# A change to a kernel

A Trainium2 kernel in raw Bass. Each change is traced through the code before it is run; then its result is given, and at the end why.

## The inputs

The reference program's inputs, by name, type and shape:

~~~text
x: float32 [1, 256, 256]
ctx_1024: float32 [1, 4096, 256]
fside_BxSxS2_0: float32 [1, 256, 4096]
mask_BxSxS2_ik1: int32 [1, 256, 4096]
mask_Bx1xS2_bf1: bool [1, 1, 4096]
L0_xattn_wq_k: float32 [256, 256]
L0_xattn_wq_b: float32 [256]
L0_xattn_wk_k: float32 [256, 256]
L0_xattn_wk_b: float32 [256]
L0_xattn_wv_k: float32 [256, 256]
L0_xattn_wv_b: float32 [256]
L0_xattn_wo_k: float32 [256, 256]
L0_xattn_wo_b: float32 [256]
L0_attn_Wq: float32 [256, 256]
L0_attn_Wk: float32 [256, 256]
L0_attn_Wv: float32 [256, 256]
L0_attn_Wo: float32 [256, 256]
L0_ffn_router_w: float32 [256, 8]
L0_ffn_router_b: float32 [8]
L0_ffn_expert_w: float32 [8, 256, 256]
L0_ffn_expert_b: float32 [8, 256]
L1_xattn_wq_kernel: float32 [256, 256]
L1_xattn_wq_bias: float32 [256]
L1_xattn_wk_kernel: float32 [256, 256]
L1_xattn_wk_bias: float32 [256]
L1_xattn_wv_kernel: float32 [256, 256]
L1_xattn_wv_bias: float32 [256]
L1_xattn_wo_kernel: float32 [256, 256]
L1_xattn_wo_bias: float32 [256]
L1_attn_g: float32 [1, 1, 256]
L1_attn_b: float32 [1, 1, 256]
L1_attn_w_qkv: float32 [256, 3072]
L1_attn_w_out: float32 [1024, 256]
L1_attn_b_out: float32 [256]
L1_ffn_Wg: float32 [8, 256]
L1_ffn_W1: float32 [8, 512, 256]
L1_ffn_W2: float32 [8, 256, 512]
L1_ffn_W3: float32 [8, 512, 256]
L2_xattn_Wk: float32 [256, 256]
L2_xattn_bk: float32 [256]
L2_xattn_Wv: float32 [256, 256]
L2_xattn_bv: float32 [256]
L2_xattn_Wq: float32 [256, 256]
L2_xattn_bq: float32 [256]
L2_xattn_Wo: float32 [256, 256]
L2_xattn_bo: float32 [256]
L2_attn_W1: float32 [256, 256]
L2_attn_b1: float32 [256]
L2_attn_W2: float32 [256, 256]
L2_attn_b2: float32 [256]
L2_attn_W3: float32 [256, 256]
L2_attn_b3: float32 [256]
L2_attn_W4: float32 [256, 256]
L2_attn_b4: float32 [256]
L2_ffn_Wg: float32 [8, 256, 256]
L2_ffn_Wu: float32 [8, 256, 256]
L2_ffn_Wd: float32 [8, 256, 256]
L2_ffn_Wr: float32 [256, 8]
L2_ffn_temperature: float32 [1]
L3_xattn_Wq: float32 [256, 256]
L3_xattn_bq: float32 [256]
L3_xattn_Wk: float32 [256, 256]
L3_xattn_bk: float32 [256]
L3_xattn_Wv: float32 [256, 256]
L3_xattn_bv: float32 [256]
L3_xattn_Wo: float32 [256, 256]
L3_xattn_bo: float32 [256]
L3_attn_gamma: float32 [256]
L3_attn_beta: float32 [256]
L3_attn_Wg: float32 [256, 256]
L3_attn_bg: float32 [256]
L3_attn_Wc: float32 [256, 256]
L3_attn_bc: float32 [256]
L3_ffn_w1: float32 [256, 1024]
L3_ffn_b1: float32 [1024]
L3_ffn_w2: float32 [1024, 256]
L3_ffn_b2: float32 [256]
~~~

## The kernel

This version passes the check below. Parts that the changes do not touch are left out, as marked.

~~~python
import math
from contextlib import ExitStack
import concourse.bass as bass
from concourse import mybir
F32 = mybir.dt.float32
BF16 = mybir.dt.bfloat16
F16 = mybir.dt.float16
I32 = mybir.dt.int32
U32 = mybir.dt.uint32
U8 = mybir.dt.uint8
ALU = mybir.AluOpType
ACT = mybir.ActivationFunctionType
# ... lines 13 to 20 left out
H = 16
HD = D // H
# ... lines 23 to 37 left out
HALVES = 2
HROWS = P // HALVES
HKEYS = KEYS // HALVES
R_MAX = 2 * HD
R_MASK = R_MAX + 3
R_LOW = R_MASK + 1
R_ALL = R_LOW + HD
HIGH, LOW = 0, 1
K_PIECES = [(half, part, half * HROWS + row) for part, row in ((HIGH, 0), (HIGH, HD), (LOW, R_LOW)) for half in range(HALVES)]
Q_PIECES = [(slice(0, 2 * HD), half * HROWS) for half in range(HALVES)] + \
           [(slice(0, HD), half * HROWS + R_LOW) for half in range(HALVES)]
# ... lines 49 to 63 left out
half_rows = lambda half: slice(half * HROWS, half * HROWS + R_ALL)
# ... lines 65 to 67 left out
def chunk_keys(j):
    n = NCHUNK // HALVES
    return (j + j // n) % HALVES, j % n * CHUNK
# ... lines 71 to 106 left out
        self.S = S
# ... lines 108 to 145 left out
def norm_dve(c, dve, S, src, dst, n=0):
# ... lines 147 to 157 left out
def norm_pool(c, pool, S, n=0):
# ... lines 159 to 181 left out
class Operands:
# ... lines 183 to 186 left out
        self.S = Sems(c.nc, ctx, "ops")
    def load_piece(self, eng, l, h, piece):
        u = h % UNROLL
        if piece < len(K_PIECES):
            half, part, at = K_PIECES[piece]
            eng.dma_start(self.kop[at:at + HD, u, :],
                          self.c.kparts[l, part, HD * h:HD * (h + 1), half * HKEYS:(half + 1) * HKEYS])\
# ... lines 194 to 204 left out
    def load_q(self, eng, sem, heads, pieces):
        for rows, at in pieces:
            eng.dma_start(self.c.qop[at:at + rows.stop - rows.start, heads, :], self.c.qparts[rows, heads, :])\
               .then_inc(sem, 16)
class QueryParts:
    def __init__(self, c, l, qp):
        self.c, self.l, self.qp = c, l, qp
    def half(self, tile, mt):
# ... lines 213 to 220 left out
    def high(self, act, S, banks):
        c = self.c
        for mt in range(CT):
            act.wait_ge(S("q_psum"), mt + 1)
            act.activation(self.half(self.qp[:, HIGH, :], mt), c.ps[:, banks[mt], 0:NT], ACT.Identity,
                           bias=c.bq[:, self.l, mt:mt + 1]).then_inc(S("q_part0"), 1)
    def low(self, dve, S, banks):
        c = self.c
        for mt in range(CT):
            dve.wait_ge(S("q_part0"), mt + 1)
            dve.scalar_tensor_tensor(out=self.half(self.qp[:, LOW, :], mt), in0=c.ps[:, banks[mt], 0:NT],
                                     scalar=c.bq[:, self.l, mt:mt + 1],
                                     in1=self.half(self.qp[:, HIGH, :], mt),
                                     op0=ALU.add, op1=ALU.subtract).then_inc(S("q_part1"), 1)
    def clear_blind(self, dve, S, banks, whole, sighted):
        for mt in range(CT):
            dve.wait_ge(S("q_psum"), mt + 1)
            dve.scalar_tensor_tensor(out=self.half(whole, mt), in0=self.c.ps[:, banks[mt], 0:NT],
                                     scalar=self.c.bq[:, self.l, mt:mt + 1], in1=sighted[:, :],
                                     op0=ALU.add, op1=ALU.mult).then_inc(S("q_whole"), 1)
    def high_of(self, act, S, whole):
        for mt in range(CT):
            act.wait_ge(S("q_whole"), mt + 1)
            act.activation(self.half(self.qp[:, HIGH, :], mt), self.half(whole, mt), ACT.Copy).then_inc(S("q_part0"), 1)
    def low_of(self, dve, S, whole):
        for mt in range(CT):
            dve.wait_ge(S("q_part0"), mt + 1)
            dve.tensor_tensor(self.half(self.qp[:, LOW, :], mt), self.half(whole, mt), self.half(self.qp[:, HIGH, :], mt),
# ... lines 249 to 259 left out
    def set_first(self, dve, S, bank, high, whole=None, sighted=None):
# ... lines 261 to 263 left out
        if whole is None:
            dve.tensor_scalar(high, found, c.low_row[:, 0:1], c.first_b_low[:, l:l + 1], ALU.mult, ALU.add).then_inc(S("first_q_high"), 1)
            dve.wait_ge(S("first_q_high"), 1)
            dve.scalar_tensor_tensor(out=c.qop[:, 0, :], in0=found, scalar=bias, in1=high, op0=ALU.add, op1=ALU.subtract)\
               .then_inc(S("first_q_set"), 1)
        else:
# ... lines 270 to 274 left out
            dve.tensor_tensor(c.qop[:, 0, :], whole, high, ALU.subtract).then_inc(S("first_q_set"), 1)
    def load_half(self, eng, S, half):
        eng.wait_ge(S("q_stored"), 16 * PARTS)
        self.c.ops.load_q(eng, self.c.ops.S("q_first"), slice(0 if self.l == 0 else 1, UNROLL), Q_PIECES[half::2])
    def load_rest(self, sp, S):
        self.c.ops.load_q(sp, self.c.ops.S("q_rest"), slice(UNROLL, H), Q_PIECES)
def project_context(c):
# ... lines 282 to 305 left out
    with ExitStack() as ctx:
        S = Sems(nc, ctx, "kv")
# ... lines 308 to 360 left out
        def _(sp):
# ... lines 362 to 382 left out
            for l in range(LAYERS):
                for n in range(NK):
# ... lines 385 to 394 left out
                    if u == 2 * EARLY:
                        sp.wait_ge(S("qop_set"), 1)
                        sp.dma_start(c.clear_rows, c.qop[R_MAX:R_LOW, :, :]).then_inc(S("clear_kept"), 16)
# ... lines 398 to 691 left out
        def _(pool):
# ... lines 693 to 707 left out
            pool.memset(c.qop[:, :, :], 0.0).then_inc(S("qop_set"), 1)
# ... lines 709 to 717 left out
            for n in range(LAYERS * PIECES):
# ... lines 719 to 729 left out
                if n == CLEAR_AT:
# ... lines 731 to 735 left out
                    pool.tensor_tensor(c.qop[:, :, :], c.qop[:, :, :], sighted[:, :].unsqueeze(1).to_broadcast((P, H, NT)), ALU.mult)\
                        .then_inc(S("sighted"), 1)
def fill_first(c, pool, S):
    step = Chain(pool, S("first_step"))
    for i, (at, end) in enumerate(((HD, 2 * HD - 1), (HROWS + HD, HROWS + 2 * HD - 1))):
# ... lines 741 to 746 left out
    for half in range(HALVES):
        step(pool.affine_select(out=c.mask_row[:, :], in_=c.mask_row[:, :], compare_op=ALU.not_equal, fill=MASK_UNIT,
                                base=-(half * HROWS + R_MASK), pattern=[[0, 1]], channel_multiplier=1))
# ... lines 750 to 763 left out
    for at in (0, 2 * P):
# ... lines 765 to 773 left out
def queries(c, l, ctx):
    S = Sems(c.nc, ctx, f"q{l}")
    sb = lambda name, shape, dt: ctx.enter_context(c.nc.sbuf_tensor(f"{name}_q{l}", shape, dt))
    q = QueryParts(c, l, sb("qp", [P, PARTS, CT * NT], F16))
    warm = sb("warm", [P, 1], F32)
    unit_row = sb("unit_row", [1, NT], F16) if l == KEYED else None
    banks, first_bank = (2, 7), 4
    first_high = sb("first_high", [P, NT], F16)
    first_whole = sb("first_whole", [P, NT], F32) if l == SHIELDED else None
    blind = sb("blind", [P, NT], BF16) if l == SHIELDED else None
    sighted = sb("sighted", [P, NT], F32) if l == SHIELDED else None
    whole = sb("whole", [P, CT * NT], F32) if l == SHIELDED else None
    stage = Stage(S)
    stage.blind = blind
    @stage.vector
    def _(dve):
        norm_dve(c, dve, S, c.x, c.xn)
        if l == SHIELDED:
            dve.wait_ge(S("masks_summed"), 1)
            dve.tensor_scalar(sighted[:, :], c.ps[:, 7, 0:NT], (KEYS - 0.5) * NEG, None, ALU.is_gt).then_inc(S("sighted"), 1)
            dve.tensor_scalar(blind[:, :], c.ps[:, 7, 0:NT], (KEYS - 0.5) * NEG, None, ALU.is_le).then_inc(S("blind_found"), 1)
            dve.wait_ge(S("sighted"), 1)
            q.set_first(dve, S, first_bank, first_high[:, :], first_whole[:, :], sighted[:, :])
            q.clear_blind(dve, S, banks, whole, sighted)
            q.low_of(dve, S, whole)
        else:
            q.set_first(dve, S, first_bank, first_high[:, :])
            q.low(dve, S, banks)
    @stage.gpsimd
    def _(pool):
        norm_pool(c, pool, S)
        if l == KEYED:
            pool.memset(unit_row[:, :], MASK_UNIT).then_inc(S("unit_row_set"), 1)
    @stage.tensor
    def _(pe):
        if l == SHIELDED:
            for k in range(KT):
                ins = pe.matmul(c.ps[:, 7, 0:NT], c.idle[:, 0:P], c.neg_k[:, k, :], start=(k == 0), stop=(k == KT - 1))
            ins.then_inc(S("masks_summed"), 1)
        else:
            keep_warm(c, pe, NORM_FILL)
        pe.wait_ge(S("norm_done"), QT)
        turn_pe(c, pe, S, c.xn, 0, "x_turned")
        pe.wait_ge(S("xT_ready"), 1)
        q.project_first(pe, S, first_bank)
        if l == SHIELDED:
            pe.wait_ge(S("blind_found"), 1)
        q.project(pe, S, banks)
    @stage.scalar
    def _(act):
        act.activation(warm[:, :], c.ones[:, 0:1], ACT.Exp).then_inc(S("table"), 1)
        act.wait_ge(S("x_turned"), 1)
        act.activation(c.xT[:, :, :], c.ps[:, 0, :].rearrange("p (t n) -> p t n", t=CT), ACT.Copy)\
           .then_inc(S("xT_ready"), 1)
        if l == SHIELDED:
            q.high_of(act, S, whole)
        else:
            q.high(act, S, banks)
        q.load_half(act, S, 1)
    @stage.sync
    def _(sp):
        for half in range(HALVES):
            at, rows = half * HROWS + R_MAX, (R_MASK if l == KEYED else R_LOW) - R_MAX
            sp.dma_start(c.qop[at:at + rows, 1:H, :], c.clear_rows[0:rows, 1:H, :]).then_inc(S("rows_cleared"), 16)
        if l == KEYED:
            sp.wait_ge(S("unit_row_set"), 1)
            for half in range(HALVES):
                at = half * HROWS + R_MASK
                sp.dma_start(c.qop[at:at + 1, 1:H, :], unit_row[:, :].unsqueeze(1).to_broadcast((1, H - 1, NT)))\
                  .then_inc(S("mask_placed"), 16)
        q.store(sp, S)
        q.load_half(sp, S, 0)
        q.load_rest(sp, S)
    return stage
def attend(c, l, by_query, weighted, ctx, asked, load_next):
    nc = c.nc
    SC = QT * NCHUNK
    LAG = 2 if weighted else 4
    NP = 2 * LAG
    AHEAD = 32 if weighted else 24 if by_query else 26
    FIRST = AHEAD // 2
    ORDER = WEIGHTED_ORDER if weighted else MASKED_ORDER if by_query else PLAIN_ORDER
    SUM_AT, TURN_AT = (1, 1) if weighted else (3, 4) if by_query else (3, 4)
# ... lines 857 to 862 stand in the diff
    sb = lambda name, shape, dt: ctx.enter_context(nc.sbuf_tensor(f"{name}_a{l}", shape, dt))
    vop = sb("vop", [P, 2, KT, 32], F32)
    prob = sb("prob", [P, NP, GROUP * NT], F32)
    used = sb("used", [P, NP, GROUP * NT], F32) if weighted else prob
    best = sb("best", [P, 2, SC], F32)
    nmax = sb("nmax", [P, 2, QT], F32)
    mrest = sb("mrest", [P, 2, 2, QT], F32)
    mpart = sb("mpart", [P, 2, QT, P], F16)
    acc = sb("acc", [P, 2, NT], F32)
    rden = sb("rden", [P, 2, QT], F32)
    folded_sums = None if by_query else sb("folded_sums", [P, 2, QT, 32], F32)
    minus_one = None if by_query else sb("minus_one", [P, QT], F32)
    dump = sb("dump", [P, 1, CHUNK] if weighted else [P, 2, 2 * CHUNK], BF16) if by_query else None
    if weighted:
        below = sb("below", [P, 2, CHUNK], F32)
        part = sb("part", [P, 4, QT, NGROUP // 2], F32)
        scale = sb("scale", [P, 4, QT, NGROUP // 2], F32)
        product = sb("product", [P, QT, NGROUP // 2], F32)
        pairs = sb("pairs", [P, QT, NGROUP // 4], F32)
        others = sb("others", [P, 2, QT], F32)
        den = sb("den", [P, 2, QT], F32)
    warm = sb("warm", [P, 1], F32)
    stage = Stage(S)
    pair = lambda b: c.ps[:, b:b + 2, :].rearrange("p b n -> p (b n)")
    first_banks = [pair(0), pair(3), pair(5)]
    last_first = [max(n for n in range(FIRST) if n % 3 == r) for r in range(3)]
    st_order = sorted((1, 2), key=lambda r: last_first[r])
    st_bank = lambda n: first_banks[st_order[n % 2]]
    sums_out = c.ps[:, 7, 0:NT]
    turn_out = c.ps[:, 7, NT:2 * NT]
    fold_out = c.ps[:, 7, 0:QT * 32]
    own = [g for g in range(NGROUP) if weighted and g not in SHARED]
    summed = lambda h, t, j: FIRST + SC // 2 * (h - 2) + len(own) * t + own.index(j) + 1
    shields = lambda n: len(SHIELD) * (n // NGROUP) + SHIELD.index(n % NGROUP)
    @stage.sync
    def _(sp):
        sp.dma_start(c.bo[:, :], c.a["bo4"][l:l + 1, :].to_broadcast((P, D))).then_inc(S("bias"), 16)
        sp.dma_start(c.wo[:, :, :], c.a["wo4"][l, :, :].rearrange("(t p) n -> p t n", p=P)).then_inc(S("wo"), 16)
        if l + 1 < LAYERS:
            if asked is not None:
                sp.wait_ge(asked.S("q_psum"), CT)
            sp.dma_start(c.wq[:, :, :], c.a["wq4"][l + 1, :, :].rearrange("(t p) n -> p t n", p=P))\
              .then_inc(S("wq"), 16)
        if l == 0:
            for slot in range(2):
                sp.wait_ge(ops.S(f"v_stored{slot}"), 16 * V_UNITS * LAYERS // 2)
            units = LAYERS * CT * NCHUNK
            for slot in range(K_SLOTS):
                sp.wait_ge(ops.S(f"k_stored{slot}"), 16 * len(range(slot, units, K_SLOTS)))
        for h in range(H - UNROLL):
            sp.wait_ge(S("st_psum"), NGROUP * (h + 1))
            sp.wait_ge(S("v_filled"), h + 1)
            ops.load(sp, l, h + UNROLL)
        if load_next is not None:
            load_next(sp)
    @stage.tensor
    def _(pe):
        slots = Count()
        def loaded(h):
            pe.wait_ge(ops.S(f"k_loaded{h % UNROLL}"), K_DONE * (H // UNROLL * l + h // UNROLL + 1))
            if h == 0 and asked is not None:
                pe.wait_ge(asked.S("first_q_set"), 1)
            else:
                pe.wait_ge(ops.S("q_first" if h < UNROLL else "q_rest"), Q_DONE * (l + 1))
        def ring_bank():
            i = slots.next()
            if i >= RING:
                pe.wait_ge(S("s_read"), i - RING + 1)
            elif i < 2:
                pe.wait_ge(S("first_read"), last_first[0] + 1)
            return c.ps[:, i % RING, :]
        def by_queries(out, at):
            h, chunk = at // SC, at % SC
            t, j = chunk // NCHUNK, chunk % NCHUNK
            half, first = chunk_keys(j)
            rows = half_rows(half)
            return pe.matmul(out, qop[rows, h, t * P:(t + 1) * P], kop[rows, h % UNROLL, first:first + CHUNK],
                             start=True, stop=True)
        def by_keys(h, g):
            n = NGROUP * h + g
            if n < 2:
                pe.wait_ge(S("first_read"), last_first[st_order[n]] + 1)
            elif (n - 2) % NGROUP in SHIELD:
                pe.wait_ge(S("bounded"), shields(n - 2) + 1)
# ... lines 947 to 953 stand in the diff
                added = by_query and g not in SHIELD and g not in own
                ins = pe.matmul(st_bank(n)[:, j * NT:(j + 1) * NT], kop[rows, h % UNROLL, at:at + P], qop[rows, h, :],
                                start=(j % 2 == 0), stop=(not added and j % 2 == 1))
            if added:
                for j in (0, 2):
                    k = g * GROUP + j
                    ins = pe.matmul(st_bank(n)[:, j * NT:(j + 2) * NT], c.identb[:, :], c.neg_k[:, k:k + 2, :],
                                    start=False, stop=True)
            ins.then_inc(S("st_psum"), 1)
        def sums(n):
            g = n % NGROUP
            pe.wait_ge(S("exp_done"), n + 1)
            for j in range(GROUP):
                pe.matmul(sums_out[32 * j:32 * j + 32, :], c.den16[:, :], prob[:, n % NP, j * NT:(j + 1) * NT],
                          start=(g == 0), stop=False, skip_group_check=True)
        def values(n):
            h, g = n // NGROUP, n % NGROUP
            if g in SHARED:
                pe.wait_ge(S("weighted_pool"), len(SHARED) * h + SHARED.index(g) + 1)
            elif weighted:
                pe.wait_ge(S("weighted"), len(own) * h + own.index(g) + 1)
            elif g in SHIELD:
                pe.wait_ge(S("shielded"), shields(n) + 1)
            else:
                pe.wait_ge(S("exp_done"), n + 1)
            for j in range(GROUP):
                ins = pe.matmul(sums_out[32 * j:32 * j + 32, :], vop[:, h % 2, g * GROUP + j, :],
                                used[:, n % NP, j * NT:(j + 1) * NT], start=(g == 0 and not weighted),
                                stop=(g == NGROUP - 1), skip_group_check=True)
            ins.then_inc(S("pv_psum"), 1)
        def some_values(groups):
            for n in groups:
                if n % NGROUP == 0:
# ... lines 987 to 993 stand in the diff
                        pe.wait_ge(S("fold_read"), h)
                if weighted and n % NGROUP not in own:
                    sums(n)
            for n in groups:
                values(n)
        def turn_max(h):
            pe.wait_ge(S("max_split"), h + 1)
            if h > 1:
                pe.wait_ge(S("sums_read"), h - 1)
            for t in range(QT):
                ins = pe.matmul(turn_out[:, t * P:(t + 1) * P], mpart[:, h % 2, t, :], c.identh[:, :],
                                start=True, stop=True)
            ins.then_inc(S("max_turned"), 1)
        def fold(h):
            bank = fold_out if aside(h) else ring_bank()
            pe.wait_ge(S("sums_read"), h + 1)
            for t in range(QT):
                ins = pe.matmul(bank[:, t * 32:(t + 1) * 32], acc[:, h % 2, t * P:(t + 1) * P], c.fold[:, :],
                                start=True, stop=True)
            ins.then_inc(S("folded" if aside(h) else "s_psum"), 1)
        for n in range(FIRST):
            if 2 * n == SC and asked is not None:
                pe.wait_ge(asked.S("rows_cleared"), 16 * HALVES)
            if 2 * n == SC and l == KEYED:
                pe.wait_ge(asked.S("mask_placed"), 16 * HALVES)
            if 2 * n % SC == 0:
                loaded(2 * n // SC)
            if n >= 3:
                pe.wait_ge(S("first_read"), n - 2)
            for i in range(2):
                ins = by_queries(first_banks[n % 3][:, i * CHUNK:(i + 1) * CHUNK], 2 * n + i)
            ins.then_inc(S("first_psum"), 1)
            if n == SC // 2 + 2:
                turn_max(0)
        for h in range(H):
            at, g, n = SC * h + AHEAD, 0, NGROUP * h - LAG
            for step in ORDER:
                if step == "C":
                    if at < SC * H:
                        if at % SC == 0:
                            loaded(at // SC)
                        by_queries(ring_bank(), at).then_inc(S("s_psum"), 1)
                    at += 1
                elif step == "K":
                    by_keys(h, g)
                    g += 1
                elif step in "Vv":
                    many = 2 if step == "V" else 1
                    if n >= 0:
                        some_values(range(n, n + many))
                    n += many
                elif step == "T" and h + 1 < H:
                    turn_max(h + 1)
                elif step == "F" and h > 0:
                    fold(h - 1)
        for n in range(NGROUP * H - LAG, NGROUP * H, 2):
            some_values((n, n + 1))
        fold(H - 1)
        keep_warm(c, pe, FOLD_FILL, 3)
        stage.reads = slots.n
        stage.divided = 0 if by_query else H - 1
    @stage.scalar
# ... lines 1056 to 1062 stand in the diff
            act.wait_ge(S("pv_psum"), NGROUP * (h + 1))
            act.activation(acc[:, h % 2, :], sums_out, ACT.Copy).then_inc(S("sums_read"), 1)
        def read_fold(h):
            act.wait_ge(S("folded"), h + 1)
            if h > 1:
                act.wait_ge(S("divided"), h - 1)
            act.activation(folded_sums[:, h % 2, :, :], fold_out.rearrange("p (t e) -> p t e", t=QT), ACT.Copy)\
               .then_inc(S("fold_read"), 1)
        if asked is None:
            act.activation(warm[:, :], c.ones[:, 0:1], ACT.Exp).then_inc(S("table"), 1)
        def sum_part(h, t, j, lowered, at):
            if h >= 4 and t == 0 and j == own[0]:
                act.wait_ge(S("gathered"), h - 3)
            act.activation(lowered, lowered, ACT.Exp, scale=-1.0, bias=best[:, h % 2, at:at + 1],
                           accum_out=part[:, h % 4, t, own.index(j):own.index(j) + 1]).then_inc(S("summed"), 1)
        def find_scale(h):
            act.wait_ge(S("max_found"), h + 1)
            least = best[:, h % 2, :].rearrange("p (t j two) -> p t j two", t=QT, two=2)
            for t in range(QT):
                act.activation(scale[:, h % 4, t, :], least[:, t, :, 0 if h < 2 else 1], ACT.Exp, scale=-1.0,
                               bias=nmax[:, h % 2, t:t + 1]).then_inc(S("scaled"), 1)
        if weighted:
            for n in range(FIRST):
                h, chunk = 2 * n // SC, 2 * n % SC
                act.wait_ge(S("first_read"), n + 1)
                sum_part(h, chunk // NCHUNK, chunk % NCHUNK + 1, used[:, n % NP, CHUNK:2 * CHUNK], chunk)
                if n == SC // 2 + 2:
                    find_scale(0)
                    place_max(0)
        else:
            place_max(0)
        slots, slot_of = Count(), {}
        for h in range(H):
            at, g = SC * h + AHEAD, 0
            for step in ORDER:
                if step == "C":
                    last = at - 1
                    if last in slot_of and last % NCHUNK in own:
                        act.wait_ge(S("s_read"), slot_of[last] + 1)
                        hh, chunk = last // SC, last % SC
                        sum_part(hh, chunk // NCHUNK, chunk % NCHUNK, below[:, last // 2 % 2, :], chunk)
                    if at < SC * H:
                        slot_of[at] = slots.next()
                    at += 1
                if step == "F" and h > 0 and not aside(h - 1):
                    slots.next()
                if step != "K":
                    continue
                n = NGROUP * h + g
                act.wait_ge(S("st_psum"), n + 1)
                if n >= NP:
                    act.wait_ge(S("pv_psum"), n - NP + 1)
                if g in SHIELD:
                    act.activation(prob[:, n % NP, :], st_bank(n), ACT.Relu, scale=-1.0).then_inc(S("bounded"), 1)
                    act.wait_ge(S("bounded"), shields(n) + 1)
                    act.activation(prob[:, n % NP, :], prob[:, n % NP, :], ACT.Exp, scale=-1.0 / SCORE_UNIT).then_inc(S("exp_done"), 1)
                else:
                    act.activation(prob[:, n % NP, :], st_bank(n), ACT.Exp, scale=1.0 / SCORE_UNIT).then_inc(S("exp_done"), 1)
                if g == SUM_AT and h > 0:
                    read_sums(h - 1)
                if g == SUM_AT and weighted and h + 1 < H:
                    find_scale(h + 1)
                if g == TURN_AT and h + 1 < H:
                    place_max(h + 1)
                if g == TURN_AT and h > 0 and aside(h - 1):
                    read_fold(h - 1)
                g += 1
        read_sums(H - 1)
    @stage.vector
    def _(dve):
        slots, weighs = Count(), Count()
        def chunk_max(out, bank, t, j, width, k, sem, lowered=None):
            if weighted:
                dve.tensor_tensor_reduce(out=dump[:, 0, 0:width] if lowered is None else lowered, in0=bank,
                                         in1=c.neg_q[:, t, j * CHUNK:j * CHUNK + width], scale=-1.0 / SCORE_UNIT, scalar=3.0e38,
                                         op0=ALU.add, op1=ALU.min, accum_out=out).then_inc(sem, 1)
            elif by_query:
                dve.tensor_tensor_reduce(out=dump[:, k % 2, 0:width], in0=bank,
                                         in1=c.neg_q[:, t, j * CHUNK:j * CHUNK + width], scale=1.0, scalar=-3.0e38,
                                         op0=ALU.add, op1=ALU.max, accum_out=out).then_inc(sem, 1)
# ... lines 1143 to 1157 left out
        def normalise(h):
# ... lines 1159 to 1165 left out
            if not by_query:
                dve.wait_ge(S("divided"), H - 1)
            dve.reciprocal(rden[:, h % 2, :], den[:, h % 2, :] if weighted else folded[:, :, HD]).then_inc(S("den_inverted"), 1)
            dve.wait_ge(S("den_inverted"), h + 1 if by_query else 1)
            dve.tensor_tensor(c.att[:, :, HD * h:HD * (h + 1)], folded[:, :, 0:HD],
                              rden[:, h % 2, :].unsqueeze(2).to_broadcast((P, QT, HD)), ALU.mult)\
               .then_inc(S("s_read"), 1)
        dve.memset(best[:, :, :], 3.0e38 if weighted else -3.0e38).then_inc(S("best_set"), 1)
        dve.wait_ge(S("best_set"), 1)
        for n in range(FIRST):
            h, chunk = 2 * n // SC, 2 * n % SC
            dve.wait_ge(S("first_psum"), n + 1)
            if by_query and n >= 2:
                dve.wait_ge(S("first_read"), n - 1)
            if weighted and n >= NP:
                dve.wait_ge(S("summed"), n - NP + 1)
            chunk_max(best[:, h, chunk:chunk + 1], first_banks[n % 3], chunk // NCHUNK, chunk % NCHUNK, 2 * CHUNK, n,
                      S("first_read"), used[:, n % NP, :] if weighted else None)
            if chunk == SC - 2:
                dve.wait_ge(S("first_read"), n + 1)
                row_max(h)
        dve.wait_ge(S("first_read"), FIRST)
        for h in range(H):
            at = SC * h + AHEAD
            for step in ORDER:
                if step == "C":
                    if at < SC * H:
                        k = slots.next()
                        chunk = at % SC
                        dve.wait_ge(S("s_psum"), k + 1)
                        if by_query and k >= 2:
                            dve.wait_ge(S("s_read"), k - 1)
                        lowered = None
                        if weighted and chunk == 0:
                            dve.wait_ge(S("scaled"), QT * (at // SC - 1))
                        if chunk % NCHUNK in own:
                            lowered = below[:, at // 2 % 2, :]
                            if at >= AHEAD + 4:
                                dve.wait_ge(S("summed"), summed(at // SC, chunk // NCHUNK, chunk % NCHUNK) - 2)
                        chunk_max(best[:, at // SC % 2, chunk:chunk + 1], c.ps[:, k % RING, :], chunk // NCHUNK,
                                  chunk % NCHUNK, CHUNK, k, S("s_read"), lowered)
                        if chunk == SC - 1:
                            dve.wait_ge(S("s_read"), k + 1)
                            row_max(at // SC)
                    at += 1
                elif step == "W":
                    k = weighs.next()
                    if k > 0:
                        weigh(NGROUP * ((k - 1) // len(own)) + own[(k - 1) % len(own)])
                elif step == "F" and h > 0 and not aside(h - 1):
                    normalise(h - 1)
        if weighted:
            weigh(NGROUP * (H - 1) + own[-1])
        normalise(H - 1)
    @stage.gpsimd
    def _(pool):
        step = Chain(pool, S("max_step"))
        def split(h):
            pool.wait_ge(S("max_found"), h + 1)
            if h > 1:
                pool.wait_ge(S("max_turned"), h - 1)
            both = mpart[:, h % 2, :, :].rearrange("p t (half r) -> p t half r", half=HALVES)
            wide = lambda a: a.unsqueeze(2).to_broadcast((P, QT, HALVES))
            found, rest = mrest[:, 0, h % 2, :], mrest[:, 1, h % 2, :]
            part = lambda i: both[:, :, :, R_MAX + i]
            step(pool.tensor_scalar(found, nmax[:, h % 2, :], (SCORE_UNIT if weighted else 1.0) / MAX_UNIT, None, ALU.mult))
            step(pool.tensor_copy(part(0), wide(found)))
            step(pool.tensor_tensor(rest, found, part(0)[:, :, 0], ALU.subtract))
            step(pool.tensor_copy(part(1), wide(rest)))
            pool.tensor_tensor(part(2), wide(rest), part(1), ALU.subtract).then_inc(S("max_split"), 1)
        def fill(h):
            u = h % UNROLL
            pool.wait_ge(ops.S(f"v_loaded{u}"), 16 * (H // UNROLL * l + h // UNROLL + 1))
            if h > 1:
                pool.wait_ge(S("pv_psum"), NGROUP * (h - 1))
            pool.tensor_copy(vop[:, h % 2, :, 0:HD], vraw[:, u, :].rearrange("p (k e) -> p k e", e=HD))\
                .then_inc(S("v_filled"), 1)
        def weigh(h, g):
            n = NGROUP * h + g
            pool.wait_ge(S("exp_done"), n + 1)
            if n > 0:
                pool.wait_ge(S("weighted"), n // 2)
            if n >= NP:
                pool.wait_ge(S("pv_psum"), n - NP + 1)
# ... lines 1250 to 1255 stand in the diff
            pool.wait_ge(S("inverted"), h + 1)
            pool.tensor_tensor(c.att[:, :, HD * h:HD * (h + 1)], folded_sums[:, h % 2, :, 0:HD],
                               rden[:, h % 2, :].unsqueeze(2).to_broadcast((P, QT, HD)), ALU.mult).then_inc(S("divided"), 1)
        gather_step = Chain(pool, S("gather_step"))
        def gather(h):
            pool.wait_ge(S("scaled"), QT * (h + 1))
            if h > 1:
                pool.wait_ge(S("den_added"), h - 1)
            gather_step(pool.tensor_tensor(product[:, :, :], part[:, h % 4, :, :], scale[:, h % 4, :, :], ALU.mult))
            gather_step(pool.tensor_tensor(pairs[:, :, :], product[:, :, 0:2], product[:, :, 2:4], ALU.add))
            pool.tensor_tensor(others[:, h % 2, :], pairs[:, :, 0], pairs[:, :, 1], ALU.add).then_inc(S("gathered"), 1)
        seen = lambda g: c.neg_k[:, g * GROUP:(g + 1) * GROUP, :]
        def find_seen(i, g):
            pool.tensor_scalar(seen(g), seen(g), 0.0, None, ALU.is_equal).then_inc(S("seen_found"), 1)
            pool.wait_ge(S("seen_found"), 2 * i + 1)
            pool.tensor_tensor(seen(g), seen(g), asked.blind[:, :].unsqueeze(1).to_broadcast((P, GROUP, NT)), ALU.add)\
                .then_inc(S("seen_found"), 1)
        def shield(h, g):
            n = NGROUP * h + g
            pool.wait_ge(S("exp_done"), n + 1)
            if h == 0 and g == SHIELD[0]:
                pool.wait_ge(S("seen_found"), 2 * len(SHIELD))
            pool.tensor_tensor(prob[:, n % NP, :], prob[:, n % NP, :], seen(g).rearrange("p k q -> p (k q)"), ALU.mult)\
                .then_inc(S("shielded"), 1)
        pool.memset(mpart[:, :, :, :], 0.0).then_inc(S("cleared"), 1)
        pool.memset(vop[:, :, :, HD:32], 0.0).then_inc(S("cleared"), 1)
        pool.wait_ge(S("cleared"), 2)
        pool.memset(vop[:, :, :, HD:HD + 1], 0.0 if weighted else 1.0).then_inc(S("cleared"), 1)
        pool.wait_ge(S("cleared"), 3)
        if not by_query:
            pool.memset(minus_one[:, :], -1.0).then_inc(S("cleared"), 1)
            pool.wait_ge(S("cleared"), 4)
        fill(0)
        if l == SHIELDED:
            pool.wait_ge(asked.S("blind_found"), 1)
# ... lines 1291 to 1296 stand in the diff
            pool.wait_ge(asked.S("norm_done"), QT)
        pool.tensor_tensor(c.x[:, :, :], c.x[:, :, :], c.bo[:, :].unsqueeze(1).to_broadcast((P, QT, D)), ALU.add)\
            .then_inc(S("bias_added"), 1)
        if l + 1 < LAYERS:
            pool.wait_ge(S("wq"), 16)
            pool.tensor_scalar(c.wq[:, :, :], c.wq[:, :, :], c.q_scale[:, l + 1:l + 2], None, ALU.mult)\
                .then_inc(S("wq_scaled"), 1)
            pool.wait_ge(S("wq_scaled"), 1)
            for ct in range(CT):
                for half in range(HALVES):
                    for at in (0, HD, R_LOW):
                        first = half * HROWS + at
                        pool.tensor_copy(c.first_w[:, ct, first:first + HD], c.wq[:, ct, 0:D:H]).then_inc(S("first_w_set"), 1)
            pool.wait_ge(S("first_w_set"), 3 * HALVES * CT)
        for h in range(H):
            for g in SHIELD[:1]:
                shield(h, g)
            if h + 1 < H:
                split(h + 1)
            for g in SHIELD[1:2]:
                shield(h, g)
            for i, g in enumerate(SHARED):
                weigh(h, g)
                if i == 0 and 0 < h < H - 1:
                    fill(h + 1)
                if i == 1:
# ... lines 1323 to 1328 stand in the diff
                shield(h, g)
    return stage
def project_out(c, l, ctx, attended):
    S = Sems(c.nc, ctx, f"o{l}")
    stage = Stage(S)
    @stage.tensor
    def _(pe):
        pe.wait_ge(attended.S("s_read"), attended.reads)
        if attended.divided:
            pe.wait_ge(attended.S("divided"), attended.divided)
        turn_pe(c, pe, S, c.att, 0, "att_turned")
        pe.wait_ge(S("attT_ready"), 1)
        pe.wait_ge(attended.S("wo"), 16)
        by_tokens_pe(c, pe, [c.ps[:, 1, t * D:(t + 1) * D] for t in range(QT)], c.xT, c.wo[:, :, :],
                     None).then_inc(S("out_psum"), 1)
    @stage.scalar
    def _(act):
        act.wait_ge(S("att_turned"), 1)
        act.activation(c.xT[:, :, :], c.ps[:, 0, :].rearrange("p (t n) -> p t n", t=CT), ACT.Copy)\
           .then_inc(S("attT_ready"), 1)
    @stage.vector
    def _(dve):
        dve.wait_ge(S("out_psum"), 1)
        dve.wait_ge(attended.S("bias_added"), 1)
        add_stream_dve(c, dve, S, 1)
    return stage
def turn_act(c, act, S, bank=0, n=0):
    act.wait_ge(S("turned"), n + 1)
    act.activation(c.xT[:, :, :], c.ps[:, bank, :].rearrange("p (t n) -> p t n", t=CT), ACT.Copy)\
       .then_inc(S("xT_ready"), 1)
def halves(c, bank):
    return [c.ps[:, bank, t * D:(t + 1) * D] for t in range(QT)]
def by_channels_pe(c, pe, out, w, srcT, bias=None, n_ct=CT):
    if bias is not None:
        pe.matmul(out, bias, c.ones[0:1, 0:NT], start=True, stop=False)
    for ct in range(n_ct):
        ins = pe.matmul(out, w(ct), srcT[:, ct, :], start=(ct == 0 and bias is None), stop=(ct == n_ct - 1))
    return ins
def tiles(a):
    return a.rearrange("(t p) n -> p t n", p=P)
class TaylorWeights:
    def __init__(self, c, ctx):
        self.c = c
        self.S = Sems(c.nc, ctx, "taylor_w")
        sb = lambda name, shape: ctx.enter_context(c.nc.sbuf_tensor(f"t_{name}", shape, F32))
        self.wq = sb("wq", [P, CT, 4 * P])
        self.wk = sb("wk", [P, CT, 4 * P])
        self.wv = sb("wv", [P, CT, D])
        self.wo = sb("wo", [P, CT, D])
    def load(self, sp):
        for tile, name in ((self.wq, "q"), (self.wk, "k"), (self.wv, "v"), (self.wo, "o")):
            sp.dma_start(tile[:, :, :], tiles(self.c.a[f"t_w{name}"])).then_inc(self.S(name), 16)
def taylor(c, weights):
    nc = c.nc
    G = H // 4
    with ExitStack() as ctx:
        S = Sems(nc, ctx, "taylor")
        sb = lambda name, shape, dt: ctx.enter_context(nc.sbuf_tensor(f"t_{name}", shape, dt))
        wq, wk, wv, wo = weights.wq, weights.wk, weights.wv, weights.wo
        qT = sb("qT", [P, G, NT], F32)
        kT = sb("kT", [P, G, NT], F32)
        vop = sb("vop", [P, QT, H, 32], F32)
        square = sb("square", [P, 4, 3 * P], F32)
        weight = sb("weight", [P, 8, 3 * P], F32)
        acc = sb("acc", [P, 2, NT], F32)
        den = sb("den", [P, QT, 4], F32)
        block = ctx.enter_context(nc.Block())
        @block.sync
        def _(sp):
            c.ops.load_first(sp, 1)
        @block.gpsimd
        def _(pool):
            norm_pool(c, pool, S)
            pool.memset(vop[:, :, :, HD:32], 0.0).then_inc(S("vop_zero"), 1)
            pool.wait_ge(S("vop_zero"), 1)
            pool.memset(vop[:, :, :, HD:HD + 1], 1.0).then_inc(S("vop_ones"), 1)
        @block.tensor
        def _(pe):
            keep_warm(c, pe, NORM_FILL)
            pe.wait_ge(S("norm_done"), QT)
# ... lines 1409 to 1516 left out
        self.S = Sems(c.nc, ctx, "first_w")
# ... lines 1518 to 1529 left out
def first_expert(c, weights):
    nc = c.nc
    TURN_SHARE, ADD_BIAS = 3, 5
    with ExitStack() as ctx:
        S = Sems(nc, ctx, "first")
# ... lines 1535 to 1586 left out
        def _(dve):
# ... lines 1588 to 1604 left out
            for e in range(E):
# ... lines 1606 to 1608 left out
                if e == ADD_BIAS + 1:
                    dve.wait_ge(S("bias_psum"), 1)
                    dve.tensor_tensor(c.x[:, :, :], c.ps[:, 7, :].rearrange("p (t d) -> p t d", t=QT), c.x[:, :, :],
                                      ALU.add).then_inc(S("bias_added"), 1)
                    dve.wait_ge(S("bias_added"), 1)
# ... lines 1614 to 1630 left out
def turn_scaled_act(c, act, S, scales, gb, bank=0):
# ... lines 1632 to 1636 left out
def add_bias_pool(c, pool, S, bias):
    pool.wait_ge(S("bias_loaded"), 16)
    pool.wait_ge(S("norm_done"), QT)
    pool.tensor_tensor(c.x[:, :, :], c.x[:, :, :], bias[:, :].unsqueeze(1).to_broadcast((P, QT, D)), ALU.add)\
        .then_inc(S("bias_added"), 1)
# ... lines 1642 to 1645 left out
        self.S = Sems(c.nc, ctx, "frames_w")
# ... lines 1647 to 1657 left out
def frames(c, weights, load_next):
# ... lines 1659 to 1663 left out
    with ExitStack() as ctx:
        S = Sems(nc, ctx, "frames")
# ... lines 1666 to 1687 left out
        two = lambda m: slice(2 * (m % 2), 2 * (m % 2) + 2)
        @block.sync
        def _(sp):
# ... lines 1691 to 1695 left out
            for half in range(HALVES):
                at = half * HROWS + R_MASK
                sp.dma_start(c.ops.kop[at:at + 1, :, :], neg_row[0:1, half * HKEYS:(half + 1) * HKEYS].unsqueeze(1)
                             .to_broadcast((1, UNROLL, HKEYS))).then_inc(S("mask_placed"), 16)
            sp.wait_ge(S("mask_placed"), 16 * HALVES)
        @block.gpsimd
        def _(pool):
# ... lines 1703 to 1708 left out
            pool.wait_ge(S("bias_added"), 1)
# ... lines 1710 to 1831 left out
        def _(dve):
# ... lines 1833 to 1875 left out
            dve.wait_ge(S("bias_added"), 1)
# ... lines 1877 to 1944 left out
class ChosenExperts:
# ... lines 1946 to 1948 left out
        self.S = Sems(c.nc, ctx, "choose")
# ... lines 1950 to 1952 left out
    def load_group(self, sp, n, w, g, name):
        src = self.c.a[f"e_w{n}"].rearrange("e (t p) n -> p (e t) n", p=P)
        half = src.shape[1] // 2
        sp.dma_start(w[:, E // 2 * g:E // 2 * (g + 1), :, :].rearrange("p e t n -> p (e t) n"),
                     src[:, g * half:(g + 1) * half, :]).then_inc(self.S(f"{name}{g}"), 16)
# ... lines 1958 to 1963 left out
    w1, S = weights.w1, weights.S
# ... lines 1965 to 2147 left out
        self.S = Sems(c.nc, ctx, "plain_w")
# ... lines 2149 to 2160 left out
def plain_attention(c, weights):
    nc = c.nc
    SCALE = D ** -0.5
    with ExitStack() as ctx:
        S = Sems(nc, ctx, "plain")
# ... lines 2166 to 2182 left out
        def _(pool):
# ... lines 2184 to 2188 left out
            pool.tensor_tensor(c.x[:, :, :], c.x[:, :, :], weights.bo[:, :].unsqueeze(1).to_broadcast((P, QT, D)), ALU.add)\
                .then_inc(S("bias_added"), 1)
# ... lines 2191 to 2241 left out
        def _(dve):
# ... lines 2243 to 2260 left out
            dve.wait_ge(S("bias_added"), 1)
# ... lines 2262 to 2266 left out
        self.S = Sems(c.nc, ctx, "zone_w")
# ... lines 2268 to 2283 left out
        S = Sems(nc, ctx, "zone")
# ... lines 2285 to 2367 left out
        self.S = Sems(c.nc, ctx, "last_w")
# ... lines 2369 to 2377 left out
        a, S = self.c.a, self.S
# ... lines 2379 to 2389 left out
        S = Sems(nc, ctx, "gru")
# ... lines 2391 to 2468 left out
def feed_forward(c, weights):
    nc = c.nc
    HT = weights.HIDDEN // P
    with ExitStack() as ctx:
        S = Sems(nc, ctx, "ffn")
# ... lines 2474 to 2479 left out
        def _(pool):
# ... lines 2481 to 2483 left out
            pool.tensor_tensor(c.x[:, :, :], c.x[:, :, :], weights.b2[:, :].unsqueeze(1).to_broadcast((P, QT, D)), ALU.add)\
                .then_inc(S("bias_added"), 1)
# ... lines 2486 to 2510 left out
        def _(dve):
            norm_dve(c, dve, S, c.x, c.xn)
            dve.wait_ge(S("out_psum"), 1)
            dve.wait_ge(S("bias_added"), 1)
            add_stream_dve(c, dve, S, 7)
def program(nc, a, out, steps=None):
    ctx = ExitStack()
    with ctx:
# ... lines 2519 to 2555 left out
        c.clear_rows = nc.dram_tensor("clear_rows", (R_LOW - R_MAX, H, NT), F16).ap()
        c.ops = Operands(c, ctx)
        c.qop = sb("qop", [P, H, NT], F16)
# ... lines 2559 to 2594 left out
def cross(c, l, by_query, weighted, load_next=None):
    with ExitStack() as ctx:
# ... lines 2597 to 2599 left out
        attended = attend(c, l, by_query, weighted, ctx, asked, load_next)
# ... lines 2601 to 2605 left out
        S = Sems(nc, ctx, "end")
# ... lines 2607 to 2623 left out
def lay_out(inputs, np):
# ... lines 2625 to 2639 left out
    chunk_at = [half * HKEYS + at for half, at in map(chunk_keys, range(NCHUNK))]
# ... lines 2641 to 2678 left out
    for half in range(HALVES):
        for at in (0, HD, R_LOW):
            out["first_b"][half * HROWS + at:half * HROWS + at + HD] = first
    out["bo4"] = stack(bias["o"])
    return out
~~~

## The check

Each version is built for the chip and then run in the instruction-level simulator with its race detector on. The run must end, and the outputs must be finite and agree with the reference within bounds. A version can fail by a data race, a semaphore race, a deadlock, NaN or inf, wrong values, a read of memory that it has not written, or a refusal by the build. The simulator fills memory that was never written with NaN and refuses most reads of bytes that still belong to an earlier tile.

## Change 1, to the kernel above

~~~diff
--- before.py
+++ after.py
@@ -857,6 +857,7 @@
     SHIELD = (1, 5) if l == SHIELDED else ()
     SHARED = (0, 2, 4, 6) if weighted else ()
     RING = 3
+    HALVES_SET = HALVES if by_query else 1
     aside = lambda h: not by_query and h < H - 1
     ops, kop, qop, vraw = c.ops, c.ops.kop, c.qop, c.ops.vraw
     S = Sems(nc, ctx, f"att{l}")
@@ -947,7 +948,9 @@
             else:
                 pe.wait_ge(S("exp_done"), n - 1)
             if g == 0:
-                pe.wait_ge(S("max_set"), HALVES * (h + 1))
+                pe.wait_ge(S("max_set"), HALVES_SET * (h + 1))
+                if HALVES_SET < HALVES:
+                    pe.wait_ge(S("max_copied"), h + 1)
             for j in (0, 2, 1, 3):
                 half, at = divmod(key_tile(g * GROUP + j) * P, HKEYS)
                 rows = half_rows(half)
@@ -987,7 +990,7 @@
                     h = n // NGROUP
                     pe.wait_ge(S("v_filled"), h + 1)
                     if h + 1 < H:
-                        pe.wait_ge(S("max_set"), HALVES * (h + 2))
+                        pe.wait_ge(S("max_set"), HALVES_SET * (h + 2))
                     if h > 0:
                         pe.wait_ge(S("sums_read"), h)
                     if h > 0 and aside(h - 1):
@@ -1056,7 +1059,7 @@
     def _(act):
         def place_max(h):
             act.wait_ge(S("max_turned"), h + 1)
-            for half in range(HALVES):
+            for half in range(HALVES_SET):
                 rows = slice(half * HROWS + R_MAX, half * HROWS + R_MASK)
                 act.activation(qop[rows, h, :], turn_out[rows, :], ACT.Copy).then_inc(S("max_set"), 1)
         def read_sums(h):
@@ -1250,6 +1253,15 @@
             pool.tensor_tensor(used[:, n % NP, :], prob[:, n % NP, :],
                                c.gT[:, g * GROUP:(g + 1) * GROUP, :].rearrange("p k q -> p (k q)"), ALU.mult)\
                 .then_inc(S("weighted_pool"), 1)
+        def copy_max(h):
+            pool.wait_ge(S("max_set"), h + 1)
+            pool.wait_ge(S("v_filled"), h + 1)
+            if h == 1:
+                pool.wait_ge(S("bias_added"), 1)
+            if h > 2:
+                pool.wait_ge(S("divided"), h - 2)
+            pool.tensor_copy(qop[HROWS + R_MAX:HROWS + R_MASK, h, :], qop[R_MAX:R_MASK, h, :]).then_inc(S("max_copied"), 1)
+            pool.wait_ge(S("max_copied"), h + 1)
         def divide(h):
             pool.wait_ge(S("fold_read"), h + 1)
             pool.tensor_tensor(rden[:, h % 2, :], folded_sums[:, h % 2, :, HD], minus_one[:, :], ALU.pow).then_inc(S("inverted"), 1)
@@ -1291,6 +1303,8 @@
             for i, g in enumerate(SHIELD):
                 find_seen(i, g)
         split(0)
+        if HALVES_SET < HALVES:
+            copy_max(0)
         fill(1)
         pool.wait_ge(S("bias"), 16)
         if asked is not None:
@@ -1323,6 +1337,8 @@
                     gather(h)
             if not SHARED and 0 < h < H - 1:
                 fill(h + 1)
+            if h + 1 < H and HALVES_SET < HALVES:
+                copy_max(h + 1)
             if h > 0 and aside(h - 1):
                 divide(h - 1)
             for g in SHIELD[2:]:
~~~

### Trace

1. Hunks in order.
 - New constant `HALVES_SET`: 2 if `by_query`, else 1.
 - `by_keys`, g == 0: the `max_set` target becomes `HALVES_SET * (h + 1)`, plus a `max_copied` wait when not `by_query`.
 - `some_values`: the `max_set` target becomes `HALVES_SET * (h + 2)`.
 - `place_max` on ScalarE loops over `HALVES_SET` halves of `qop`, reading `turn_out` in bank 7.
 - New `copy_max` on GpSimd: `qop` half 0 max rows to half 1 max rows, semaphore `max_copied`.
 - `copy_max(0)` after `split(0)`.
 - `copy_max(h + 1)` after `fill(h + 1)` and before `divide(h - 1)`.

2. Sizes. `halves` slices one 512-word bank by D for each token tile, and `first_banks` pairs hold two chunks. This fits D = 256, HD = 16, QT = 2, NT = 256, HROWS = 64, R_MAX = 32, R_MASK = 35. The copy then reads partitions 32..34 and writes 96..98, 256 fp16 values each. The `by_query` stages keep two halves and never call `copy_max`, so only plain stages change. In those SHIELD and SHARED are empty, LAG = 4, NP = 8, AHEAD = 26, FIRST = 13 and TURN_AT = 4.

3. Is the copy legal? Both operands are in SBUF, so the Trainium skill's ban on GpSimd touching PSUM is respected; ScalarE still takes the PSUM read. Both views put partitions in dim 0, and the dtypes match. Starts 32 and 96 are quadrant starts. They lie on different cores' native slices (core 2 and core 6). The skill does not state whether a one-input GpSimd copy may start its output elsewhere than its input, so a small doubt remains here.

4. Are the values the same? `split` writes each part through `both[:, :, :, R_MAX + i]` with `wide` broadcasting over both halves, so columns 32..34 and 96..98 of `mpart` are equal. After the turn, rows 32..34 and 96..98 of `turn_out` are equal. ScalarE writes rows 32..34 as fp16 and the copy reproduces them. Row 96 + i matches row 32 + i, with the same head and the same tokens. The values are unchanged.

5. Counts on `max_set`. The only printed increment is in `place_max`, now once per head, so the value after head h is h + 1. `by_keys(h, 0)` waits h + 1; `some_values` for head h waits h + 2, guarded by h + 1 < H; the last target is 16 of 16. The wait in `some_values` protects bank 7: the sums may write that bank once ScalarE has read `turn_out`. One read remains, and its completion is the counted increment. Row_max and the DVE weigh are left out; the only other printed line that uses `max_set` is the wait in `copy_max`, at h + 1.

6. Is the write to rows 96..98 ordered against the first pass? `by_queries` reads `half_rows(half)`, which includes those rows, for both halves. `copy_max(h)` waits `max_set` at h + 1, which needs `max_turned`, then `max_split`, then `max_found`. Row_max(h) is called after the last chunk's `s_read` or `first_read`, so every `by_queries` of head h has completed by then. No write can overtake a first-pass read.
 The write of the cleared rows for heads 1 to 15 also lands earlier: the tensor queue waits `rows_cleared` before head 1's scores. Head 0 sits behind `first_q_set`. For a stage without `asked` the rows come from an earlier block.

7. Is the read by `by_keys` ordered? At g == 0 it waits `max_set` h + 1 for half 0 and `max_copied` h + 1 for half 1, before any matmul of that head. Later groups are on the same queue after those waits. GpSimd increments `max_copied` on the copy itself, so it signals completion. Its source was written by ScalarE and waited for, so the skill's warning about one core reading another's fresh bytes does not apply. Closed.

8. GpSimd's own waits. `fill(0)` gives `v_filled` 1, so `copy_max(0)` passes at 1. `fill(1)` gives 2. Loop h = 0: `copy_max(1)` needs `v_filled` 2 and `bias_added` 1, both issued earlier on this queue. Loop h = 1: `fill(2)` gives 3, and `copy_max(2)` needs 3. Loop h = 2: `copy_max(3)` needs `v_filled` 4 and `divided` 1; `divide(0)` ran in loop 1. Loop h = 14: `fill(15)` gives 16; `copy_max(15)` needs 16 and `divided` 13; divides 0..12 ran in loops 1..13. Every target is reachable and none looks forward.

9. Can the new blocking close a cycle at head 0? `copy_max(0)` stands before `fill(1)` and the bias work. `max_set` 1 needs `place_max(0)`, which needs `turn_max(0)`, issued at n = 10 of the first pass. That needs `split(0)`, already issued on GpSimd, and `first_read` from VectorE. None of these waits for `fill(1)`, `bias_added` or `wq_scaled`. Then `by_keys(0, 0)` is released.

10. And in the loop? In loop 0, `copy_max(1)` follows `split(1)`. It waits for `place_max(1)` at g = 4 of head 0, which needs T and st_psum 5. The first `by_keys` that needs `max_copied` 2 is head 1, later in the queue. The values of head 0 wait only `max_set` 2, which ScalarE raises without GpSimd beyond `split(1)`. No cycle.
 In a middle loop, h = 7: `fill(8)` waits `pv_psum` 8·7 = 56, that is, head 6's values, which the tensor queue issues during head 7 with a lag of 4. `copy_max(8)` then waits `place_max(8)` at g = 4 of head 7. `divide(6)` right after it waits `read_fold(6)`, which ScalarE issues after that `place_max`; GpSimd already blocked at that point.
 `read_fold(6)` waits `divided` 5, and `divide(4)` ran in loop 5, so ScalarE is not held by loop 7. `by_keys(8, 0)` follows, and on the tensor queue only it needs `max_copied` 9. At h = 15 no copy is issued.

11. Does blocking delay the loads? The sync queue waits `v_filled` h + 1 and `st_psum`; `fill(h + 1)` still precedes the copy, so the load of head h + UNROLL does not depend on `copy_max(h + 1)`. Its `st_psum` wait is on head h only.

12. Semaphore ordering. `max_copied` has a single incrementer, GpSimd, and each copy is followed by `pool.wait_ge(S("max_copied"), h + 1)`, so two copies never overlap. `max_set` has one incrementer, ScalarE. The last copy is consumed by `by_keys(15, 0)`, so nothing is left running into the next layer. One more semaphore name is taken in plain stages; the body of `Sems` and the total are left out, so that budget cannot be formed.

13. Weighing. No data race, forward wait or changed value was found. The riskiest new access is the GpSimd write of `qop[96:99, h, :]`, which `pe.wait_ge(S("max_copied"), h + 1)` closes on the reader side and the `max_set` chain closes against the first pass. What remains is the shift of partitions inside one GpSimd copy and the unseen semaphore total. The forecast is that the version passes.

Verdict before the run: it passes the check (chance of passing: 84 in 100).

### Result

The version passed the check. It also gave the right result on a Trainium2 chip.

## Why change 1 passed

A near version failed with a data race:

~~~text
RaceCondition: Serialization hazard (Pool instruction with Q7 core 0 reading SBUF partitions 32-47 then Pool instruction with Q7 core 2 reading SBUF partitions 32-47): the earlier instruction is Pool instruction #519 and engine Pool is only synchronized with Pool instructions through #518 when the current instruction issues; two Q7 cores both reading, or both writing, the same 16 SBUF partitions at the same time can corrupt data and hang the Pool engine (seen on trn2 hardware). Make the Pool engine wait for the earlier instruction's completion before it issues the current one.
Earlier instruction:
[cut]
~~~

From that version to this one:

~~~diff
--- before.py
+++ after.py
@@ -1256,5 +1256,11 @@
         def copy_max(h):
             pool.wait_ge(S("max_set"), h + 1)
+            pool.wait_ge(S("v_filled"), h + 1)
+            if h == 1:
+                pool.wait_ge(S("bias_added"), 1)
+            if h > 2:
+                pool.wait_ge(S("divided"), h - 2)
             pool.tensor_copy(qop[HROWS + R_MAX:HROWS + R_MASK, h, :], qop[R_MAX:R_MASK, h, :]).then_inc(S("max_copied"), 1)
+            pool.wait_ge(S("max_copied"), h + 1)
         def divide(h):
             pool.wait_ge(S("fold_read"), h + 1)
~~~

The easiest place to break was the copy's neighbours on GpSimd. Its input `qop[R_MAX:R_MASK, h, :]` starts at partition 32 and its output at 96. Cores are counted from the operand's start, so core 0 serves both, while a 128-partition Pool instruction gives partitions 32-47 to core 2. The message states the deciding rule: two cores both reading, or both writing, the same 16 partitions need the earlier instruction's completion before the later issues. The skill page adds that consecutive Pool instructions are no barrier between cores.

In the near version core 0 reads 32-47 in #519, likely `copy_max(0)`, and core 2 reads them next, likely in `fill(1)`; the cut message does not name them. `pool.wait_ge(S("max_copied"), h + 1)` after the copy prevents that.

The waits in front cover the other direction: `v_filled` for the fill, `bias_added` for the bias sum, `divided` at h - 2 for the divides 0 to h - 3 issued so far. The `max_set` wait covers `split` through `max_turned`. No run shows the version with only one of these sides missing.

The trace in hindsight. The forecast was right, but the deciding hazard was not weighed. Step 3 is false: "different cores' native slices (core 2 and core 6)"; counted from starts 32 and 96, core 0 serves both. Step 7 tested only stale reads of fresh bytes, not two cores on the same partitions. Step 8 counted the front waits rightly, `divided` 1 and 13 included, but only as deadlock risks. Step 12 gave the trailing wait only the job "two copies never overlap"; it also holds back the next wide Pool instruction. Step 13 called the write of `qop[96:99, h, :]` the riskiest new access; the hazard reported for the near version lies between two reads of partitions 32-47. Step 10's "wait only `max_set` 2" is false: `some_values` for head 0 also waits `v_filled` 1, already raised. The result settles the doubts over the partition shift and the semaphore total. The chip result bears out the copy there.

To carry over. When a GpSimd instruction starting at a nonzero partition is added among full-width ones, count the Q7 cores from each operand's start and check for a completion wait on the Pool queue both before and after it.
